# Layer-0 edge distance norm computed per block inside the gather pass instead of over full-width arrays in the following phase

A Trainium2 kernel in raw Bass, reviewed for correctness before it was run.

## The reference

~~~python
import numpy as np
import jax
import jax.numpy as jnp
def _softmax(x, axis=-1):
    return jax.nn.softmax(x, axis=axis)
def _gelu(x):
    return jax.nn.gelu(x, approximate=True)
def _silu(x):
    return jax.nn.silu(x)
def _sigmoid(x):
    return jax.nn.sigmoid(x)
def _layernorm(x, axis=-1, eps=1e-05):
    m = jnp.mean(x, axis=axis, keepdims=True)
    v = jnp.var(x, axis=axis, keepdims=True)
    return (x - m) / jnp.sqrt(v + eps)
def _scatter_add(tgt, idx, src, axis=0):
    return tgt.at[idx].add(src)
def _segment_sum(src, seg, n):
    return jax.ops.segment_sum(src, seg, n)
kernel_name = 'mk_gnn_preln_d2_gnn_r8_2175cc'
def setup_inputs(seed: int=0):
    np.random.seed(seed)
    _w = jnp.asarray
    def _rec_inputs():
        import jax
        import jax.numpy as jnp
        _gk = jax.random.key(seed)
        x = -4.176e-05 + 0.08273 * jax.random.normal(jax.random.fold_in(_gk, 1), (12500, 64), jnp.float32)
        _s = jax.random.randint(jax.random.fold_in(_gk, 2), (200000,), 0, 12500, jnp.int32)
        _d = jax.random.randint(jax.random.fold_in(_gk, 3), (200000,), 0, 12500, jnp.int32)
        _loop = jnp.arange(12500, dtype=jnp.int32)
        src = jnp.concatenate([_s, _d, _loop])
        dst = jnp.concatenate([_d, _s, _loop])
        _o = jnp.argsort(dst, stable=True)
        src = src[_o]
        dst = dst[_o]
        edge_attr_4 = 0.000398945 + 1.00003 * jax.random.normal(jax.random.fold_in(_gk, 11), (412500, 4), jnp.float32)
        return (x, src, dst, edge_attr_4)
    x, src, dst, edge_attr_4 = _rec_inputs()
    def _L0_gnn_setup():
        import jax, jax.numpy as jnp
        import numpy as np
        MIN_NORM = 1e-15
        C = 1.0
        ALPHA = 0.2
        def artanh(x):
            x = jnp.clip(x, -1.0 + 1e-07, 1.0 - 1e-07)
            return 0.5 * (jnp.log1p(x) - jnp.log1p(-x))
        def _norm(x):
            return jnp.maximum(jnp.linalg.norm(x, axis=-1, keepdims=True), MIN_NORM)
        def mobius_matvec(m, x, c):
            sqrt_c = jnp.sqrt(c)
            x_norm = _norm(x)
            mx = x @ m.T
            mx_norm = _norm(mx)
            res = jnp.tanh(mx_norm / x_norm * artanh(sqrt_c * x_norm)) * mx / (mx_norm * sqrt_c)
            return jnp.where(jnp.all(mx == 0, axis=-1, keepdims=True), 0.0, res)
        def mobius_add(x, y, c):
            x2 = jnp.sum(x * x, -1, keepdims=True)
            y2 = jnp.sum(y * y, -1, keepdims=True)
            xy = jnp.sum(x * y, -1, keepdims=True)
            num = (1 + 2 * c * xy + c * y2) * x + (1 - c * x2) * y
            denom = 1 + 2 * c * xy + c * c * x2 * y2
            return num / jnp.maximum(denom, MIN_NORM)
        def sqdist(p1, p2, c):
            sqrt_c = jnp.sqrt(c)
            d = artanh(sqrt_c * jnp.linalg.norm(mobius_add(-p1, p2, c), axis=-1)) * 2.0 / sqrt_c
            return d * d
        def logmap0(p, c):
            sqrt_c = jnp.sqrt(c)
            p_norm = _norm(p)
            return p / p_norm / sqrt_c * artanh(sqrt_c * p_norm)
        def expmap0(u, c):
            sqrt_c = jnp.sqrt(c)
            u_norm = _norm(u)
            return jnp.tanh(sqrt_c * u_norm) * u / (sqrt_c * u_norm)
        def proj(x, c):
            norm = _norm(x)
            maxnorm = (1.0 - 0.004) / jnp.sqrt(c)
            return jnp.where(norm > maxnorm, x / norm * maxnorm, x)
        N, E, D_IN, D_OUT = (6250, 150000, 64, 64)
        key = jax.random.key(seed)
        k1, k2, k3, k4 = jax.random.split(key, 4)
        u = 0.1 * jax.random.normal(k1, (N, D_IN), jnp.float32)
        x = proj(expmap0(u, C), C)
        row = jnp.concatenate([jnp.arange(N, dtype=jnp.int32), jax.random.randint(k2, (E - N,), 0, N, dtype=jnp.int32)])
        col = jax.random.randint(k3, (E,), 0, N, dtype=jnp.int32)
        edge = jnp.stack([row, col])
        limit = float(np.sqrt(2.0) * np.sqrt(6.0 / (D_IN + D_OUT)))
        weight = jax.random.uniform(k4, (D_OUT, D_IN), jnp.float32, -limit, limit)
        return {'input': x, 'edge': edge, 'weight': weight}
    _L0_gnn_all = _L0_gnn_setup()
    _L0_gnn_in = {k: v for k, v in _L0_gnn_all.items() if k in ('weight',)}
    del _L0_gnn_all
    def _L1_gnn_setup():
        import jax, jax.numpy as jnp
        import numpy as np
        EPS = 1e-05
        def _bn_relu(x, gamma, beta):
            mu = jnp.mean(x, axis=0)
            var = jnp.mean((x - mu) ** 2, axis=0)
            return jax.nn.relu(gamma * (x - mu) / jnp.sqrt(var + EPS) + beta)
        key = jax.random.key(seed)
        ks = jax.random.split(key, 12)
        N, E, D, DE = (12500, 200000, 64, 4)
        h = jax.random.normal(ks[0], (N, D), dtype=jnp.float32)
        edge_index = jax.random.randint(ks[1], (2, E), 0, N, dtype=jnp.int64)
        edge_attr = jax.random.normal(ks[2], (E, DE), dtype=jnp.float32)
        def lin(k, fin, fout):
            s = 1.0 / np.sqrt(fin)
            kw, kb = jax.random.split(k)
            W = jax.random.uniform(kw, (fin, fout), minval=-s, maxval=s, dtype=jnp.float32)
            b = jax.random.uniform(kb, (fout,), minval=-s, maxval=s, dtype=jnp.float32)
            return (W, b)
        Wm1, bm1 = lin(ks[3], 2 * D + DE, D)
        Wm2, bm2 = lin(ks[4], D, D)
        Wu1, bu1 = lin(ks[5], 2 * D, D)
        Wu2, bu2 = lin(ks[6], D, D)
        ones = jnp.ones((D,), jnp.float32)
        zeros = jnp.zeros((D,), jnp.float32)
        return {'h': h, 'edge_index': edge_index, 'edge_attr': edge_attr, 'Wm1': Wm1, 'bm1': bm1, 'gm1': ones, 'betm1': zeros, 'Wm2': Wm2, 'bm2': bm2, 'gm2': ones, 'betm2': zeros, 'Wu1': Wu1, 'bu1': bu1, 'gu1': ones, 'betu1': zeros, 'Wu2': Wu2, 'bu2': bu2, 'gu2': ones, 'betu2': zeros}
    _L1_gnn_all = _L1_gnn_setup()
    _L1_gnn_in = {k: v for k, v in _L1_gnn_all.items() if k in ('Wm1', 'bm1', 'gm1', 'betm1', 'Wm2', 'bm2', 'gm2', 'betm2', 'Wu1', 'bu1', 'gu1', 'betu1', 'Wu2', 'bu2', 'gu2', 'betu2')}
    del _L1_gnn_all
    return {'x': x, 'src': src, 'dst': dst, 'edge_attr_4': edge_attr_4, 'L0_gnn_weight': _L0_gnn_in['weight'], 'L1_gnn_Wm1': _L1_gnn_in['Wm1'], 'L1_gnn_bm1': _L1_gnn_in['bm1'], 'L1_gnn_gm1': _L1_gnn_in['gm1'], 'L1_gnn_betm1': _L1_gnn_in['betm1'], 'L1_gnn_Wm2': _L1_gnn_in['Wm2'], 'L1_gnn_bm2': _L1_gnn_in['bm2'], 'L1_gnn_gm2': _L1_gnn_in['gm2'], 'L1_gnn_betm2': _L1_gnn_in['betm2'], 'L1_gnn_Wu1': _L1_gnn_in['Wu1'], 'L1_gnn_bu1': _L1_gnn_in['bu1'], 'L1_gnn_gu1': _L1_gnn_in['gu1'], 'L1_gnn_betu1': _L1_gnn_in['betu1'], 'L1_gnn_Wu2': _L1_gnn_in['Wu2'], 'L1_gnn_bu2': _L1_gnn_in['bu2'], 'L1_gnn_gu2': _L1_gnn_in['gu2'], 'L1_gnn_betu2': _L1_gnn_in['betu2']}
def reference(x, src, dst, edge_attr_4, L0_gnn_weight, L1_gnn_Wm1, L1_gnn_bm1, L1_gnn_gm1, L1_gnn_betm1, L1_gnn_Wm2, L1_gnn_bm2, L1_gnn_gm2, L1_gnn_betm2, L1_gnn_Wu1, L1_gnn_bu1, L1_gnn_gu1, L1_gnn_betu1, L1_gnn_Wu2, L1_gnn_bu2, L1_gnn_gu2, L1_gnn_betu2):
    import jax
    import jax.numpy as jnp
    def _L0_gnn_ref(input, edge, weight):
        import jax, jax.numpy as jnp
        import numpy as np
        MIN_NORM = 1e-15
        C = 1.0
        ALPHA = 0.2
        def artanh(x):
            x = jnp.clip(x, -1.0 + 1e-07, 1.0 - 1e-07)
            return 0.5 * (jnp.log1p(x) - jnp.log1p(-x))
        def _norm(x):
            return jnp.maximum(jnp.linalg.norm(x, axis=-1, keepdims=True), MIN_NORM)
        def mobius_matvec(m, x, c):
            sqrt_c = jnp.sqrt(c)
            x_norm = _norm(x)
            mx = x @ m.T
            mx_norm = _norm(mx)
            res = jnp.tanh(mx_norm / x_norm * artanh(sqrt_c * x_norm)) * mx / (mx_norm * sqrt_c)
            return jnp.where(jnp.all(mx == 0, axis=-1, keepdims=True), 0.0, res)
        def mobius_add(x, y, c):
            x2 = jnp.sum(x * x, -1, keepdims=True)
            y2 = jnp.sum(y * y, -1, keepdims=True)
            xy = jnp.sum(x * y, -1, keepdims=True)
            num = (1 + 2 * c * xy + c * y2) * x + (1 - c * x2) * y
            denom = 1 + 2 * c * xy + c * c * x2 * y2
            return num / jnp.maximum(denom, MIN_NORM)
        def sqdist(p1, p2, c):
            sqrt_c = jnp.sqrt(c)
            d = artanh(sqrt_c * jnp.linalg.norm(mobius_add(-p1, p2, c), axis=-1)) * 2.0 / sqrt_c
            return d * d
        def logmap0(p, c):
            sqrt_c = jnp.sqrt(c)
            p_norm = _norm(p)
            return p / p_norm / sqrt_c * artanh(sqrt_c * p_norm)
        def expmap0(u, c):
            sqrt_c = jnp.sqrt(c)
            u_norm = _norm(u)
            return jnp.tanh(sqrt_c * u_norm) * u / (sqrt_c * u_norm)
        def proj(x, c):
            norm = _norm(x)
            maxnorm = (1.0 - 0.004) / jnp.sqrt(c)
            return jnp.where(norm > maxnorm, x / norm * maxnorm, x)
        N = input.shape[0]
        h = mobius_matvec(weight, input, C)
        dist = sqdist(h[edge[0]], h[edge[1]], C)[None, :]
        edge_h = C / (C + dist)
        h_e = logmap0(h, C)
        edge_h_e = logmap0(edge_h, C)[0]
        edge_e = jnp.exp(-jax.nn.leaky_relu(edge_h_e, ALPHA))
        e_rowsum = jax.ops.segment_sum(edge_e, edge[0], num_segments=N)[:, None]
        h_prime = jax.ops.segment_sum(edge_e[:, None] * h_e[edge[1]], edge[0], num_segments=N)
        out = jax.nn.elu(h_prime / e_rowsum)
        return proj(expmap0(out, C), C)
    def _L1_gnn_ref(h, edge_index, edge_attr, Wm1, bm1, gm1, betm1, Wm2, bm2, gm2, betm2, Wu1, bu1, gu1, betu1, Wu2, bu2, gu2, betu2):
        import jax, jax.numpy as jnp
        import numpy as np
        EPS = 1e-05
        def _bn_relu(x, gamma, beta):
            mu = jnp.mean(x, axis=0)
            var = jnp.mean((x - mu) ** 2, axis=0)
            return jax.nn.relu(gamma * (x - mu) / jnp.sqrt(var + EPS) + beta)
        N = h.shape[0]
        src = edge_index[0]
        dst = edge_index[1]
        x = jnp.concatenate([h[src], h[dst], edge_attr], axis=-1)
        x = _bn_relu(x @ Wm1 + bm1, gm1, betm1)
        msg = _bn_relu(x @ Wm2 + bm2, gm2, betm2)
        aggr = jax.ops.segment_sum(msg, src, num_segments=N)
        u = jnp.concatenate([h, aggr], axis=-1)
        u = _bn_relu(u @ Wu1 + bu1, gu1, betu1)
        out = _bn_relu(u @ Wu2 + bu2, gu2, betu2)
        return out
    edge_index = jnp.stack([src, dst])
    h = jnp.maximum(_layernorm(x, axis=-1), 0.0)
    x = x + _L0_gnn_ref(h, edge_index, L0_gnn_weight)
    h = jnp.maximum(_layernorm(x, axis=-1), 0.0)
    x = x + _L1_gnn_ref(h, edge_index, edge_attr_4, L1_gnn_Wm1, L1_gnn_bm1, L1_gnn_gm1, L1_gnn_betm1, L1_gnn_Wm2, L1_gnn_bm2, L1_gnn_gm2, L1_gnn_betm2, L1_gnn_Wu1, L1_gnn_bu1, L1_gnn_gu1, L1_gnn_betu1, L1_gnn_Wu2, L1_gnn_bu2, L1_gnn_gu2, L1_gnn_betu2)
    return x
_drawn_inputs = setup_inputs
def setup_inputs(seed=0):
    import zlib
    import numpy as np
    out = dict(_drawn_inputs(seed))
    spreads = {'L1_gnn_gm1': (1.0, 0.2),
     'L1_gnn_betm1': (0.0, 0.1),
     'L1_gnn_gm2': (1.0, 0.2),
     'L1_gnn_betm2': (0.0, 0.1),
     'L1_gnn_gu1': (1.0, 0.2),
     'L1_gnn_betu1': (0.0, 0.1),
     'L1_gnn_gu2': (1.0, 0.2),
     'L1_gnn_betu2': (0.0, 0.1)}
    factors = {}
    for name, (base, spread) in spreads.items():
        noise = np.random.default_rng([zlib.crc32(name.encode()), seed]).standard_normal(out[name].shape)
        drawn = base * np.exp(spread * noise) if base else spread * noise
        out[name] = jnp.asarray(drawn.astype(out[name].dtype))
    for name, factor in factors.items():
        out[name] = (out[name] * factor).astype(out[name].dtype)
    return out
~~~

## The kernel before

This version passed the check below.

Parts that the change does not touch are left out, as marked.

~~~python
from contextlib import ExitStack
import numpy as np
import concourse.bass as bass
from concourse import mybir
F32 = mybir.dt.float32
BF16 = mybir.dt.bfloat16
I32 = mybir.dt.int32
ALU = mybir.AluOpType
ACT = mybir.ActivationFunctionType
AX = mybir.AxisListType.X
ds = bass.ds
P = 128
N, D, E = 12500, 64, 412500
NCH = -(-N // P)
NC = NCH + 1
NFAKE = NCH * P
NROW = NC * P
COLS = 3224
LASTE = E - (P - 1) * COLS
UNIT = 31
RB = 4 * UNIT
NRB = COLS // RB
PIECE = COLS // 4
REC = 8
TB = 16
NBLK = -(-(COLS + 2 * NC) // TB)
NBLK += NBLK % 2
NT = NBLK * TB
SLOTS = NT * P
NPR = NT // 2
TCOL = -(-NPR // P)
ROW = 68
INVLAM, SQ, LAM, REAL = D, D + 1, D + 2, D + 3
NIT = 7
CPI = NCH // NIT
AGW = D + 1
EPS = 1e-5
BIG = 28900
CLIP = float(np.float32(1.0 - 1e-7))
MAXNORM = 1.0 - 0.004
assert COLS == NRB * RB and NCH == NIT * CPI
def build(nc, x, src, dst, attr, w0t, wm1, bm1, gm1, betm1, wm2, bm2, gm2, betm2,
          wu1, bu1, gu1, betu1, wu2, bu2, gu2, betu2, out):
    ctx = ExitStack()
    dram = lambda name, shape, dt: nc.dram_tensor(name, shape, dt, kind="Internal").ap()
# ... lines 46 to 52 left out
    with ctx:
        def sb(name, shape, dt=F32):
            return ctx.enter_context(nc.sbuf_tensor(name, shape, dt))
        phase_sems = []
        def sem(name):
            s = nc.alloc_semaphore(name)
# ... lines 59 to 65 left out
        X = sb("X", [P, NCH, D])
        HA = sb("HA", [P, NC * (D + AGW)])
        HB = HA[:, 0:NC * D]
        AG = HA[:, NC * D:NC * (D + AGW)]
# ... lines 70 to 86 left out
        ps = ctx.enter_context(nc.psum_tensor("ps", [P, 4096], F32))
        passed = {e: nc.alloc_semaphore(f"passed_{e}") for e in ("v", "a", "p", "t", "s")}
        def hold(eng, who, s, value):
            eng.wait_ge(s, value)
            eng.sem_inc(passed[who], 1)
        def chain(eng, s, loop=False):
            k = [0]
            def link(ins):
                k[0] += 1
                ins.then_inc(s, 1)
                eng.wait_ge(s, k[0])
            def done():
                eng.wait_ge(s, k[0])
                eng.sem_inc(s, -k[0])
# ... lines 101 to 109 left out
        with nc.Block() as block:
# ... lines 111 to 127 left out
            def _(v):
                v.memset(X[:, :, :], 0.0).then_inc(s_c, 1)
                v.memset(HB[:, :], 0.0).then_inc(s_c, 1)
                v.memset(AG[:, :], 0.0).then_inc(s_c, 1)
                v.wait_ge(s_p, 10)
                v.tensor_copy(iota_f[:, :], iota_i[:, :]).then_inc(s_c, 1)
# ... lines 134 to 174 left out
        TMP = AG[:, 0:NCH * D].rearrange("p (c d) -> p c d", d=D)
        MX = take(NCH * D)
        ROWS = take(NC * ROW).rearrange("p (c w) -> p c w", w=ROW)
# ... lines 178 to 180 left out
        sv = [take(NC) for _ in range(12)]
        s_v, s_a, s_t, s_w, s_st = (sem(f"n0_{k}") for k in "vatws")
        g_in, g_tr, g_cp, g_mm, g_out = (sem(f"n0g_{k}") for k in ("in", "tr", "cp", "mm", "out"))
        NPAIR = CPI // 2
# ... lines 185 to 187 left out
        with nc.Block() as block:
# ... lines 189 to 197 left out
            def _(v):
                link, k = chain(v, s_v)
                v.memset(wblk, 0.0).then_inc(s_w, 1)
                link(v.memset(ROWS, 0.0))
                layernorm(v, link, XN, VA, TMP)
                v.wait_ge(s_a, 1)
                layernorm_end(v, link, VA, RT, T1)
                assert k[0] == 14
                link(v.tensor_tensor(TMP, H3, H3, ALU.mult))
                link(v.tensor_reduce(T1, TMP, AX, ALU.add))
                link(v.tensor_scalar(T1, T1, 1e-30, None, ALU.max))
                with v.Fori(0, NIT) as i:
                    v.tensor_copy(stage, HB[:, ds(i * (CPI * D), CPI * D)]).then_inc(g_in, 1)
                    hold(v, "v", g_mm, i + 1)
                    v.tensor_copy(MX[:, ds(i * (CPI * D), CPI * D)], ps[:, 1024:1024 + CPI * D]).then_inc(g_out, 1)
                v.wait_ge(g_out, NIT)
                link(v.tensor_tensor(TMP, M3, M3, ALU.mult))
                link(v.tensor_reduce(T2, TMP, AX, ALU.add))
                link(v.tensor_scalar(T2, T2, 1e-30, None, ALU.max))
                v.wait_ge(s_a, 3)
                refine(v, link, XN, T1, RC)
                refine(v, link, MN, T2, RC)
                link(v.tensor_scalar(RT, XN, CLIP, None, ALU.min))
                v.wait_ge(s_a, 5)
                artanh_finish(v, link, RT, LP, LM, SE, T1, T2, AT)
                assert k[0] == 44, k
                link(v.reciprocal(RC, XN))
                link(v.tensor_tensor(RC, RC, MN, ALU.mult))
                link(v.tensor_tensor(RC, RC, AT, ALU.mult))
                v.wait_ge(s_a, 6)
                link(v.reciprocal(T2, MN))
                link(v.tensor_tensor(T1, T1, T2, ALU.mult))
                link(v.tensor_tensor(M3, M3, bcast(T1, D), ALU.mult))
                link(v.tensor_copy(ROWS[:, 0:NCH, 0:D], M3))
                link(v.tensor_tensor(TMP, M3, M3, ALU.mult))
                link(v.tensor_reduce(VA, TMP, AX, ALU.add))
                link(v.tensor_copy(ROWS[:, 0:NCH, SQ], VA))
                link(v.tensor_scalar(T1, VA, 1e-30, None, ALU.max))
                v.wait_ge(s_a, 7)
                refine(v, link, HN, T1, RC)
                link(v.tensor_scalar(RT, HN, CLIP, None, ALU.min))
                v.wait_ge(s_a, 9)
                artanh_finish(v, link, RT, LP, LM, SE, T1, T2, AT)
                assert k[0] == 75, k
                link(v.reciprocal(T1, HN))
                link(v.tensor_tensor(T1, T1, AT, ALU.mult))
                link(v.reciprocal(T2, T1))
                link(v.tensor_scalar(RC, padrow[:, :], -1.0, 1.0, ALU.mult, ALU.add))
                link(v.tensor_tensor(ROWS[:, 0:NCH, LAM], T1, RC, ALU.mult))
                link(v.tensor_tensor(ROWS[:, 0:NCH, INVLAM], T2, RC, ALU.mult))
                link(v.tensor_copy(ROWS[:, 0:NCH, REAL], RC))
                assert k[0] == 82, k
            @block.scalar
            def _(a):
# ... lines 252 to 270 left out
            def _(t):
                t.wait_ge(s_st, 32)
                with t.Fori(0, NIT) as i:
# ... lines 274 to 278 left out
                    for q in range(NPAIR):
                        m = t.matmul(ps[:, 1024 + q * P:1024 + (q + 1) * P], hT[:, q * P:(q + 1) * P], wblk,
                                     start=True, stop=True)
                    m.then_inc(g_mm, 1)
        end_phase()
        top[0] = 0
        s_i = HB[:, 0:COLS].bitcast(I32)
        d_i = AG[:, 0:COLS].bitcast(I32)
        S = AG[:, COLS:COLS + COLS // 2].bitcast(BF16)
        K3 = 3
        at = [COLS]
        def behind(words, dt=F32):
            a = HB[:, at[0]:at[0] + words]
            at[0] += words
            assert at[0] <= NC * D
            return a if dt == F32 else a.bitcast(dt)
        Sblk = behind(RB // 2, BF16)
# ... lines 296 to 299 left out
        SL = take(COLS // 2, BF16)
# ... lines 301 to 306 left out
        CD = 58
# ... lines 308 to 318 left out
        UPR = RB // UNIT
        s_v, s_cnt, s_cntd, s_tot, s_mm, s_pool, s_ld, s_bl, s_rk, s_clr, s_blank, s_ids, s_init = (
            sem(f"so_{k}") for k in ("v", "cnt", "cntd", "tot", "mm", "pool", "ld", "bl", "rk", "clr", "blank", "ids", "init"))
        s_cnta, s_over = sem("so_cnta"), sem("so_over")
        s_r, s_p, s_q = (sem(f"so_{k}") for k in ("chain", "pos", "step"))
        att_in = [sem(f"so_att{b}") for b in range(2)]
        st_rdy = [sem(f"so_stage{b}") for b in range(2)]
        scat = [sem(f"so_scatter{b}") for b in range(2)]
        sc_free = [sem(f"so_free{b}") for b in range(2)]
        assert NRB % 2 == 0 and LASTE > (NRB - 2) * RB
        def att_count(r):
            return 32 * (r // 2 + 1) + (16 if r * RB < LASTE < (r + 1) * RB else 0)
        with nc.Block() as block:
            @block.sync
            def _(sp):
# ... lines 334 to 345 left out
                for r in range(NRB):
                    if r >= 2:
                        sp.wait_ge(st_rdy[1], 4 * (UPR // 2) * (r - 1))
                    c0, b = r * RB, r % 2
                    n = max(min(RB, LASTE - c0), 0)
                    sp.dma_start(attb[b][0:P - 1, :], attr[0:(P - 1) * COLS, :].rearrange("(p j) w -> p j w", p=P - 1)[
                        :, c0:c0 + RB, :].rearrange("p j w -> p (j w)")).then_inc(att_in[b], 16)
# ... lines 353 to 361 left out
            def _(v):
                link, k = chain(v, s_v)
                link(v.memset(s_i, NFAKE))
                link(v.memset(d_i, N))
# ... lines 366 to 380 left out
                with v.Fori(0, CD) as c:
                    v.tensor_scalar(junk_b, S, iota_f[:, ds(c, 1)], None, ALU.is_equal, ALU.add,
                                    accum_out=cnt[:, ds(c, 1)]).then_inc(s_cnt, 1)
                    v.wait_ge(s_cnt, 1)
                    v.sem_inc(s_cnt, -1)
# ... lines 386 to 392 left out
                TOT, PRE = ps[:, 0:NC], ps[:, 512:512 + NC]
# ... lines 394 to 405 left out
                for c in range(TCOL):
                    last = v.tensor_scalar(junk[:, c * NC:(c + 1) * NC], incl, tgrid[:, c:c + 1], None,
                                           ALU.is_le, ALU.add, accum_out=idc[:, c:c + 1])
                link(last)
                link(v.tensor_scalar(idc_i, idc, float(NC - 1), None, ALU.min))
                assert k[0] == 11
                with v.Fori(0, NRB) as r:
                    link, done = chain(v, s_r, loop=True)
                    v.tensor_copy(Sblk, S[:, ds(r * RB, RB)]).then_inc(s_p, 1)
                    for q in range(K3):
# ... lines 416 to 418 left out
                    with v.Fori(0, NC // K3) as c:
# ... lines 420 to 422 left out
                        for q in range(K3):
                            v.wait_ge(s_q, q + 1)
                            v.tensor_tensor_scan(scn[q], ind[q], ind[q], cur[:, ds(c * K3 + q, 1)], ALU.add, ALU.max
                                                 ).then_inc(s_q, 1)
                        for q in range(K3):
# ... lines 428 to 444 left out
                    link(v.tensor_copy(s_i[:, ds(r * RB, RB)], pj))
                    done()
                    v.sem_inc(s_rk, 1)
            @block.tensor
            def _(t):
                t.wait_ge(s_cntd, 1)
                t.wait_ge(s_pool, 2)
                t.matmul(ps[:, 0:NC], ones[:, :], cnt, start=True, stop=True).then_inc(s_mm, 1)
                t.matmul(ps[:, 512:512 + NC], tri, cnt, start=True, stop=True).then_inc(s_mm, 1)
            @block.scalar
            def _(a):
# ... lines 456 to 458 left out
                with a.Fori(0, NC - CD) as c:
                    a.activation(junk_a, S, ACT.Sign, bias=nthr[:, ds(c + (CD - 1), 1)],
                                 accum_out=over[:, ds(c + (CD - 1), 1)]).then_inc(s_cnta, 1)
                    a.wait_ge(s_cnta, 1)
                    a.sem_inc(s_cnta, -1)
# ... lines 464 to 517 left out
        OTP = ps[:, 0:1024].bitcast(BF16)
        XS = ps[:, 1024:2048].rearrange("p (t d) -> p t d", d=D)
        XSF = ps[:, 1024:2048]
        X2 = ps[:, 2048:2048 + 3 * TB]
        RECT = ps[:, 2560:2560 + P]
        E1P = ps[:, 3072:4096]
# ... lines 524 to 578 left out
            t.sem_inc(q_used, 1)
        def copy_onehots(a, q, k):
            hold(a, "a", q.ot_done, k + 1)
            hold(a, "a", q.xs_done, k + 1)
            for n in range(2):
                last = a.activation(q.OT[:, n * 1024:(n + 1) * 1024], OTP[:, n * 1024:(n + 1) * 1024], ACT.Copy)
            last.then_inc(q.ot_cp, 1)
        def src_rows(t, q, k, table, squares=None):
            hold(t, "t", q.ot_cp, k + 2)
            hold(t, "t", q.xs_free, k + 1)
            for n in range(TB):
                if n == 0:
                    chunks = chunks_of(t, k * (TB // 2))
                c = chunks[n // 2]
                lhsT = q.OT[:, n * P:(n + 1) * P]
                for s in range(3):
                    m = t.matmul(XSF[:, n * D:(n + 1) * D], lhsT, table[:, ds(c * (3 * D) + s * D, D)],
                                 start=(s == 0), stop=(s == 2))
                if squares is not None:
                    m = t.matmul(X2[:, n * 3:n * 3 + 3], lhsT, squares[:, ds(c * 3, 3)], start=True, stop=True)
            m.then_inc(q.xs_done, 1)
        end_phase()
        top[0] = 0
        T0 = take(NC * 3 * D // 2 + 8, BF16)[:, 0:NC * 3 * D]
        T0q = T0.rearrange("p (c q d) -> p c q d", q=3, d=D)
        T2 = take((NC * 3 + 1) // 2, BF16)[:, 0:NC * 3]
        T2q = T2.rearrange("p (c q d) -> p c q d", q=3, d=1)
        mark0 = top[0]
        R0 = take(NC * ROW).rearrange("p (c w) -> p c w", w=ROW)
        R0t = AG[:, 0:NC * D].rearrange("p (c d) -> p c d", d=D)
        q2t = take(NC).unsqueeze(2)
        s_v, s_in = sem("t0_v"), sem("t0_in")
        with nc.Block() as block:
            @block.sync
            def _(sp):
                sp.dma_start(R0, h0_d.rearrange("(c p) w -> p c w", p=P)).then_inc(s_in, 16)
                sp.wait_ge(s_in, 16)
            @block.vector
            def _(v):
                link, k = chain(v, s_v)
                v.wait_ge(s_in, 16)
                piece3(v, link, R0[:, :, 0:D], R0t, T0q)
                piece3(v, link, R0[:, :, SQ:SQ + 1], q2t, T2q)
        end_phase()
        top[0] = mark0
        XY, X2a, VAL, LAMA = [take(NT) for _ in range(4)]
        mark0 = top[0]
        q0 = Pass("l0", ROW)
        prod = HB[:, NT:NT + TB * D]
        pr = prod.rearrange("p (t d) -> p t d", d=D)
        R2, Y2 = HB[:, 0:NT], AG[:, 0:NT]
        s_e = sem("l0_e")
        with nc.Block() as block:
            @block.sync
            def _(sp):
                load_records(sp, q0)
            @block.gpsimd
            def _(gp):
                gathers(gp, q0, h0_d)
            @block.scalar
            def _(a):
                for b in range(2):
                    a.sem_inc(q0.stored[b], 1)
                a.sem_inc(q0.ot_cp, 1)
                indices(a, q0, 0, 0)
                with a.Fori(0, NBLK // 2) as i:
                    for b in range(2):
                        k = i * 2 + b
                        indices(a, q0, 1 - b, i + b)
                        copy_onehots(a, q0, k)
                        hold(a, "a", q0.gath[b], i * (16 * TB) + 16 * TB)
                        a.dma_start(rows_d[ds(k, 1), :, :].rearrange("k p w -> p (k w)"), q0.G[b]
                                    ).then_inc(q0.stored[b], 16)
                for b in range(2):
                    a.wait_ge(q0.stored[b], 1 + 8 * NBLK)
            @block.tensor
            def _(t):
                for b in range(2):
                    t.sem_inc(q0.ot_used[b], 1)
                t.sem_inc(q0.xs_done, 1)
                with t.Fori(0, NBLK // 2) as i:
                    for b in range(2):
                        k = i * 2 + b
                        turn_onehots(t, q0, b, i, k)
                        src_rows(t, q0, k, T0, T2)
            @block.vector
            def _(v):
                for b in range(2):
                    v.sem_inc(q0.g_free[b], 1)
                v.sem_inc(q0.xs_free, 1)
                onehots(v, q0, 0, 0)
                with v.Fori(0, NBLK // 2) as i:
                    for b in range(2):
                        k = i * 2 + b
                        G3 = q0.G[b].rearrange("p (t w) -> p t w", w=ROW)
                        onehots(v, q0, 1 - b, i + b)
                        hold(v, "v", q0.gath[b], i * (16 * TB) + 16 * TB)
                        hold(v, "v", q0.xs_done, k + 2)
                        v.tensor_tensor(pr, XS, G3[:, :, 0:D], ALU.mult).then_inc(s_e, 1)
                        v.tensor_copy(VAL[:, ds(k * TB, TB)], G3[:, :, REAL]).then_inc(s_e, 1)
                        v.tensor_copy(Y2[:, ds(k * TB, TB)], G3[:, :, SQ]).then_inc(s_e, 1)
                        v.tensor_copy(LAMA[:, ds(k * TB, TB)], G3[:, :, LAM]).then_inc(s_e, 1)
                        v.wait_ge(s_e, 4)
                        v.sem_inc(q0.g_free[b], 1)
                        v.tensor_reduce(X2a[:, ds(k * TB, TB)], X2.rearrange("p (t q) -> p t q", q=3), AX, ALU.add
                                        ).then_inc(s_e, 1)
                        v.tensor_reduce(XY[:, ds(k * TB, TB)], pr, AX, ALU.add).then_inc(s_e, 1)
                        v.wait_ge(s_e, 5)
                        v.sem_inc(q0.xs_free, 1)
                        v.wait_ge(s_e, 6)
                        v.sem_inc(s_e, -6)
        end_phase()
        top[0] = 0
        W1, W2 = take(NT), take(NT)
        top[0] = mark0
        W3 = take(NT)
        ssq, pn, lp, lm, se, t1, t2, at_ = [take(1) for _ in range(8)]
        s_m, s_v, s_a, s_t = sem("w_m"), sem("w_v"), sem("w_a"), sem("w_t")
        with nc.Block() as block:
            @block.vector
            def _(v):
                link, k = chain(v, s_m)
                link(v.tensor_scalar(W1, XY, -2.0, 1.0, ALU.mult, ALU.add))
                link(v.tensor_tensor(W2, W1, Y2, ALU.add))
                link(v.tensor_tensor(W3, X2a, Y2, ALU.mult))
                link(v.tensor_tensor(W3, W3, W1, ALU.add))
                link(v.tensor_scalar(W3, W3, 1e-15, None, ALU.max))
                link(v.reciprocal(W3, W3))
                link(v.tensor_scalar(R2, X2a, -1.0, 1.0, ALU.mult, ALU.add))
                link(v.tensor_tensor(W1, W2, R2, ALU.mult))
                link(v.tensor_tensor(W1, W1, XY, ALU.mult))
                link(v.tensor_tensor(W2, W2, W2, ALU.mult))
                link(v.tensor_tensor(W2, W2, X2a, ALU.mult))
                link(v.tensor_tensor(R2, R2, R2, ALU.mult))
                link(v.tensor_tensor(R2, R2, Y2, ALU.mult))
                link(v.tensor_tensor(W2, W2, R2, ALU.add))
                link(v.scalar_tensor_tensor(out=R2, in0=W1, scalar=-2.0, in1=W2, op0=ALU.mult, op1=ALU.add))
                link(v.tensor_tensor(R2, R2, W3, ALU.mult))
                link(v.tensor_tensor(R2, R2, W3, ALU.mult))
                link, k = chain(v, s_v)
                link(v.tensor_scalar(R2, R2, 1e-35, 1.0, ALU.max, ALU.min))
                v.wait_ge(s_a, 1)
                refine(v, link, W1, R2, W2)
                link(v.tensor_scalar(R2, W1, CLIP, None, ALU.min))
                v.wait_ge(s_a, 3)
                link(v.tensor_tensor(W1, W1, W2, ALU.subtract))
                link(v.tensor_tensor(W1, W1, W1, ALU.mult))
                link(v.tensor_scalar(W1, W1, 1.0, None, ALU.add))
                link(v.reciprocal(W1, W1))
                link(v.tensor_tensor(R2, W1, VAL, ALU.mult))
                v.wait_ge(s_t, 1)
                link(v.tensor_scalar(ssq, ps[:, 0:1], 1e-30, None, ALU.max))
                v.wait_ge(s_a, 5)
                refine(v, link, pn, ssq, t2)
                link(v.tensor_scalar(t1, pn, CLIP, None, ALU.min))
                link(v.tensor_copy(ssq, t1))
                v.wait_ge(s_a, 7)
                artanh_finish(v, link, ssq, lp, lm, se, t1, t2, at_)
                link(v.reciprocal(t1, pn))
                link(v.tensor_tensor(t1, t1, at_, ALU.mult))
                link(v.tensor_scalar(R2, R2, t1, None, ALU.mult))
                link(v.tensor_scalar(W1, R2, 0.2, None, ALU.mult))
                link(v.tensor_tensor(R2, R2, W1, ALU.max))
                assert k[0] == 38
                link(v.memset(AG, 0.0))
                v.wait_ge(s_a, 8)
                link(v.tensor_tensor(R2, R2, LAMA, ALU.mult))
            @block.scalar
            def _(a):
                a.wait_ge(s_v, 1)
                a.activation(W1, R2, ACT.Sqrt).then_inc(s_a, 1)
                a.wait_ge(s_v, 6)
                a.activation(W1, R2, ACT.Ln, bias=1.0).then_inc(s_a, 1)
                a.activation(W2, R2, ACT.Ln, bias=1.0, scale=-1.0).then_inc(s_a, 1)
                a.wait_ge(s_v, 11)
                a.activation(W2, R2, ACT.Square, accum_out=ssq).then_inc(s_a, 1)
                a.wait_ge(s_v, 12)
                a.activation(pn, ssq, ACT.Sqrt).then_inc(s_a, 1)
                a.wait_ge(s_v, 18)
                a.activation(lp, ssq, ACT.Ln, bias=1.0).then_inc(s_a, 1)
                a.activation(lm, ssq, ACT.Ln, bias=1.0, scale=-1.0).then_inc(s_a, 1)
                a.wait_ge(s_v, 38)
                a.activation(R2, R2, ACT.Exp, scale=-1.0).then_inc(s_a, 1)
            @block.tensor
            def _(t):
                t.wait_ge(s_a, 4)
                t.matmul(ps[:, 0:1], ones[:, :], ssq, start=True, stop=True).then_inc(s_t, 1)
        class Sums:
            def __init__(self, name, width):
                self.mm_start = 0
                self.AG2 = take(NC * width)
                self.rec = [take(TB * REC) for _ in range(2)]
                self.O = [take(TB * P) for _ in range(2)]
                two = lambda k: [sem(f"{name}_{k}{b}") for b in range(2)]
                self.inn, self.oh, self.mm, self.freed = (two(k) for k in ("in", "oh", "mm", "free"))
                self.add = sem(f"{name}_add")
        def add_sums(v, q, b, i, k, width, stride, base):
            chunks = chunks_of(v, k * (TB // 2))
            for n in range(TB // 2):
                if n % (TB // 4) == 0:
                    hold(v, "v", q.mm[b], i * 2 + (q.mm_start + 1 + n // (TB // 4)))
                if n >= 2:
                    v.wait_ge(q.add, n - 1)
                o = (q.AG2 if n % 2 else AG)[:, ds(chunks[n] * width, width)]
                c0 = base + n // (TB // 4) * 512 + n % (TB // 4) * stride
                v.tensor_tensor(o, o, ps[:, c0:c0 + width], ALU.add).then_inc(q.add, 1)
            v.wait_ge(q.add, TB // 2)
            v.sem_inc(q.add, -(TB // 2))
            v.sem_inc(q.freed[b], 1)
        end_phase()
        top[0] = 0
        u0 = Sums("u0", AGW)
        u0.mm_start = 2
        G0 = [take(TB * ROW + P - ROW) for _ in range(4)]
        rec4 = [take(TB * REC) for _ in range(4)]
        in4 = [sem(f"u0_in4{g}") for g in range(4)]
        s_clr = sem("u0_clr")
        wl = [take(TB) for _ in range(2)]
        w_in = [sem(f"u0_w{b}") for b in range(2)]
        POOL0 = 5
        def each_block(eng, body):
            with eng.Fori(0, NBLK // 4) as i:
                for g in range(4):
                    body(g, i)
            for g in range(NBLK % 4):
                body(g, NBLK // 4)
        def weighted_onehots(eng, who, g, i, tiles):
# ... lines 806 to 812 left out
        with nc.Block() as block:
# ... lines 814 to 817 left out
            def _(a):
                def weights(g, i):
                    hold(a, "a", u0.mm[g % 2], i * 4 + (2 + g // 2 * 2))
                    a.activation(wl[g % 2], R2[:, ds(i * (4 * TB) + g * TB, TB)], ACT.Copy).then_inc(w_in[g % 2], 1)
                each_block(a, weights)
            @block.sync
# ... lines 824 to 872 left out
        U = take(NCH * D).rearrange("p (c d) -> p c d", d=D)
        V = take(NCH * D).rearrange("p (c d) -> p c d", d=D)
        un, sc, t1, mean, var, rt = [take(NCH) for _ in range(6)]
        s_v, s_a = sem("m_v"), sem("m_a")
        with nc.Block() as block:
            @block.vector
            def _(v):
                link, k = chain(v, s_v)
                link(v.tensor_tensor(AG, AG, u0.AG2, ALU.add))
                A3 = AG[:, 0:NCH * AGW].rearrange("p (c d) -> p c d", d=AGW)
                link(v.tensor_tensor(t1, A3[:, :, D], padrow[:, :], ALU.add))
                link(v.reciprocal(t1, t1))
                link(v.tensor_tensor(U, A3[:, :, 0:D], bcast(t1, D), ALU.mult))
                link(v.tensor_scalar(V, U, 0.0, None, ALU.min))
                v.wait_ge(s_a, 1)
                link(v.scalar_tensor_tensor(out=U, in0=U, scalar=0.0, in1=V, op0=ALU.max, op1=ALU.add))
                link(v.tensor_scalar(U, U, -1.0, None, ALU.add))
                link(v.tensor_tensor(V, U, U, ALU.mult))
                link(v.tensor_reduce(un, V, AX, ALU.add))
                link(v.tensor_scalar(un, un, 1e-30, None, ALU.max))
                v.wait_ge(s_a, 2)
                refine(v, link, rt, un, t1)
                link(v.tensor_copy(un, rt))
                v.wait_ge(s_a, 3)
                link(v.tensor_scalar(sc, sc, MAXNORM, None, ALU.min))
                link(v.reciprocal(t1, un))
                link(v.tensor_tensor(sc, sc, t1, ALU.mult))
                link(v.tensor_tensor(U, U, bcast(sc, D), ALU.mult))
                link(v.tensor_tensor(X[:, :, :], X[:, :, :], U, ALU.add))
                layernorm(v, link, mean, var, V)
                assert k[0] == 26
                v.wait_ge(s_a, 4)
                layernorm_end(v, link, var, rt, t1)
# ... lines 906 to 923 left out
        SA, SB = take(CPI * D), take(CPI * D)
# ... lines 925 to 927 left out
        PAB = ps[:, 1024:1024 + CPI * 2 * D].rearrange("p (c w) -> p c w", w=2 * D)
        W = CPI * D
        with nc.Block() as block:
            @block.sync
            def _(sp):
# ... lines 933 to 939 left out
                sp.dma_start(b_d.rearrange("(c p) d -> p c d", p=P),
                             AG[:, 0:NC * D].rearrange("p (c d) -> p c d", d=D)).then_inc(s_bd, 16)
                sp.wait_ge(s_bd, 16)
            @block.vector
            def _(v):
                v.memset(wab, 0.0).then_inc(s_w, 1)
                v.memset(AG[:, NCH * D:NC * D], 0.0).then_inc(s_w, 1)
                v.memset(T1[:, NCH * 3 * D:NC * 3 * D], 0.0).then_inc(s_w, 1)
                v.wait_ge(s_wd, 80)
                with v.Fori(0, NIT) as i:
                    v.tensor_copy(stage, HB[:, ds(i * W, W)]).then_inc(g_in, 1)
                    hold(v, "v", g_mm, i + 1)
                    link, done = chain(v, g_sp, loop=True)
                    link(v.tensor_copy(SB3, PAB[:, :, D:2 * D]))
                    link(v.tensor_copy(AG[:, ds(i * W, W)], SB))
                    link(v.tensor_tensor(SA3, PAB[:, :, 0:D], bm1b.unsqueeze(1).to_broadcast([P, CPI, D]), ALU.add))
                    piece3(v, link, SA3, SB3, T1[:, ds(i * (CPI * 3 * D), CPI * 3 * D)].rearrange(
                        "p (c q d) -> p c q d", q=3, d=D))
                    done()
                v.sem_inc(g_end, 1)
            @block.scalar
# ... lines 961 to 965 left out
            def _(t):
                t.wait_ge(s_wd, 80)
                with t.Fori(0, NIT) as i:
# ... lines 969 to 973 left out
                    for q in range(NPAIR):
                        m = t.matmul(ps[:, 1024 + q * 2 * P:1024 + (q + 1) * 2 * P], hT[:, q * P:(q + 1) * P], wab,
                                     start=True, stop=True)
                    m.then_inc(g_mm, 1)
        end_phase()
        top[0] = mark1
        q1 = Pass("l1", D)
        SUM = [take(TB * D) for _ in range(2)]
        E1 = [take(TB * D) for _ in range(2)]
        watt = take(TB // 2 * P)
        recT = take(P)
        stats = AG[:, 0:NBLK * 12]
        s_w, s_wd, s_sum, s_rt, s_rcp, s_bn, e_done, e_cp = (sem(f"l1_{k}") for k in
            ("w", "wd", "sum", "rt", "rcp", "bn", "edone", "ecp"))
# ... lines 988 to 990 left out
        with nc.Block() as block:
# ... lines 992 to 1002 left out
            def _(a):
# ... lines 1004 to 1025 left out
                indices(a, q1, 0, NBLK // 2)
                block_of(1, NBLK // 2 - 1, NBLK - 1, last=True)
                for b in range(2):
                    a.wait_ge(e_st[b], 1 + 8 * NBLK)
            @block.tensor
            def _(t):
# ... lines 1032 to 1039 left out
                def first_product(b, k):
                    hold(t, "t", s_sum, k + 1)
                    hold(t, "t", s_rcp, k + 1)
                    for p in range(TB // 2):
                        o = E1P[:, p * P:(p + 1) * P]
                        t.matmul(o, SUM[b][:, p * P:(p + 1) * P], ident[:, :], start=True, stop=False)
                        m = t.matmul(o, watt[:, p * P:(p + 1) * P], recT, start=False, stop=True)
                    m.then_inc(e_done, 1)
                def step(b, i, k):
# ... lines 1049 to 1095 left out
        NPAD = SLOTS - E
        scale1, shift1, scale2, shift2, zpad = [sb(n, [P, 1]) for n in ("scale1", "shift1", "scale2", "shift2", "zpad")]
        w2blk = sb("w2blk", [P, P])
        def batchnorm_edges(name, gamma, beta, scale, shift, bias=None, pad_of=None):
            top[0] = mark1
            mv, sums, g, be, bi, t1, t2 = take(2), take(2), take(1), take(1), take(1), take(1), take(1)
            yp, t3 = take(2), take(1)
            s_v, s_a, s_t, s_d = (sem(f"{name}_{k}") for k in "vatd")
            with nc.Block() as block:
                @block.sync
# ... lines 1106 to 1112 left out
                def _(t):
                    t.wait_ge(s_v, 5)
                    t.matmul(ps[:, 0:2], fold[:, :], sums, start=True, stop=True).then_inc(s_t, 1)
                    if pad_of is not None:
                        t.matmul(ps[:, 512:513], w2blk[:, :], pad_of[:, :], start=True, stop=True).then_inc(s_t, 1)
                @block.scalar
                def _(a):
# ... lines 1120 to 1125 left out
                def _(v):
                    link, k = chain(v, s_v)
                    link(v.bn_aggr(mv, stats))
                    link(v.tensor_tensor(t1, mv[:, 0:1], mv[:, 0:1], ALU.mult))
# ... lines 1130 to 1132 left out
                    link(v.tensor_scalar(sums[:, 1:2], t1, part, None, ALU.mult))
                    v.wait_ge(s_t, 1)
                    link(v.tensor_copy(sums, ps[:, 0:2]))
                    if pad_of is not None:
                        v.wait_ge(s_t, 2)
                        link(v.tensor_copy(yp[:, 0:1], ps[:, 512:513]))
                        link(v.tensor_tensor(yp[:, 1:2], yp[:, 0:1], yp[:, 0:1], ALU.mult))
# ... lines 1140 to 1145 left out
                    link(v.tensor_tensor(t2, sums[:, 1:2], t1, ALU.subtract))
                    link(v.tensor_scalar(t2, t2, 0.0, None, ALU.max))
                    link(v.tensor_scalar(t2, t2, EPS, None, ALU.add))
                    v.wait_ge(s_d, 96 if bias is not None else 64)
# ... lines 1150 to 1154 left out
                    refine(v, link, t3, t2, t1)
                    link(v.reciprocal(t2, t3))
                    link(v.tensor_tensor(scale, g, t2, ALU.mult))
                    link(v.tensor_tensor(t1, sums[:, 0:1], bi, ALU.subtract))
                    link(v.tensor_tensor(t1, t1, scale, ALU.mult))
                    link(v.tensor_tensor(shift, be, t1, ALU.subtract))
                    link(v.memset(yp, 0.0))
                    assert k[0] == 25
        batchnorm_edges("bn1", gm1, betm1, scale1[:, :], shift1[:, :])
        end_phase()
        top[0] = mark1
        E1 = [take(TB * D) for _ in range(2)]
        Z = [take(TB * D) for _ in range(2)]
# ... lines 1168 to 1229 left out
        Z = [take(TB * D) for _ in range(2)]
        MSG = [take(TB * D) for _ in range(2)]
        s_v, s_t = sem("v_v"), sem("v_t")
        v_z, v_y, u1_msg = ([sem(f"v_{k}{b}") for b in range(2)] for k in ("z", "y", "msg"))
        YP = [ps[:, b * 1024:(b + 1) * 1024] for b in range(2)]
        with nc.Block() as block:
            @block.tensor
            def _(t):
                t.wait_ge(s_v, 2)
                t.matmul(ps[:, 0:P], ones[:, :], t2m, start=True, stop=True)
                t.matmul(ps[:, 512:512 + P], ones[:, :], w2s, start=True, stop=True).then_inc(s_t, 1)
            @block.vector
            def _(v):
                link, k = chain(v, s_v)
                link(v.tensor_scalar(t2m, ident[:, :], scale2[:, :], None, ALU.mult))
                link(v.tensor_scalar(w2s, ident[:, :], shift2[:, :], None, ALU.mult))
                v.wait_ge(s_t, 1)
                link(v.tensor_tensor(w2s, w2blk[:, :], ps[:, 0:P], ALU.mult))
                link(v.memset(ones_b, 1.0))
# ... lines 1249 to 1258 left out
        AGS = [2048, 3072]
# ... lines 1260 to 1384 left out
        W = CPI * P
        WD = CPI * D
# ... lines 1387 to 1398 left out
        with nc.Block() as block:
# ... lines 1400 to 1408 left out
            def _(v):
                for z in (wu1p, wu2p, colp):
                    v.memset(z, 0.0).then_inc(s_w, 1)
                v.tensor_tensor(AG[:, 0:NC * D], AG[:, 0:NC * D], u1.AG2, ALU.add).then_inc(s_w, 1)
                v.wait_ge(s_w, 4)
                with v.Fori(0, NIT) as i:
# ... lines 1415 to 1447 left out
        with nc.Block() as block:
            @block.scalar
            def _(a):
                with a.Fori(0, NIT) as i:
                    a.activation(stage, Y1[:, ds(i * W, W)], ACT.Relu, bias=sh1, scale=sc1).then_inc(f_z, 1)
                    hold(a, "a", f_mm, i + 1)
                    a.activation(Y2[:, ds(i * W, W)], ps[:, 0:W], ACT.Identity, bias=colp[:, 1:2]).then_inc(f_y, 1)
                a.wait_ge(s_v, 3)
                a.activation(t3, t1, ACT.Sqrt).then_inc(s_a, 1)
# ... lines 1457 to 1471 left out
        with nc.Block() as block:
            @block.scalar
            def _(a):
                with a.Fori(0, NIT) as i:
                    a.activation(stage, Y2[:, ds(i * W, W)], ACT.Relu, bias=sh2, scale=sc2).then_inc(f_z, 1)
                    hold(a, "a", f_add, i + 1)
            @block.tensor
# ... lines 1479 to 1485 left out
            def _(v):
                XF = X[:, :, :].rearrange("p c d -> p (c d)")
# ... lines 1488 to 1499 left out
_INS = ['x', 'src', 'dst', 'edge_attr_4', 'L0_gnn_weight',
# ... lines 1501 to 1503 left out
def kernel(**inputs):
# ... lines 1505 to 1510 left out
    for name in _INS:
# ... lines 1512 to 1516 left out
        args.append(nc.dram_tensor(f"in_{name}_dram", a.shape, _mybir.dt.from_np(a.dtype), kind="ExternalInput").ap())
    args.append(nc.dram_tensor("out_0_dram", (N, D), _mybir.dt.float32, kind="ExternalOutput").ap())
# ... lines 1519 to 1522 left out
~~~

## The change

The Möbius-difference norm of each edge needs only x·y, |x|² and |y|², and the gather pass already produces these one block of 16 tiles at a time. The change evaluates the squared norm on `[P, TB]` scratch as soon as a block's three values exist, and writes only the clamped result into `R2`. The full-width arrays `XY`, `X2a`, `Y2` and `W3` go away, together with the 18 full-width vector operations that opened the weight phase. The weight phase then starts directly at the square root, with its semaphore thresholds lowered by one.

~~~diff
--- before.py
+++ after.py
@@ -620,15 +620,37 @@
                 piece3(v, link, R0[:, :, 0:D], R0t, T0q)
                 piece3(v, link, R0[:, :, SQ:SQ + 1], q2t, T2q)
         end_phase()
         top[0] = mark0
-        XY, X2a, VAL, LAMA = [take(NT) for _ in range(4)]
+        VAL, LAMA = [take(NT) for _ in range(2)]
         mark0 = top[0]
         q0 = Pass("l0", ROW)
         prod = HB[:, NT:NT + TB * D]
         pr = prod.rearrange("p (t d) -> p t d", d=D)
-        R2, Y2 = HB[:, 0:NT], AG[:, 0:NT]
-        s_e = sem("l0_e")
+        R2 = HB[:, 0:NT]
+        xy, x2, y2, w1, w2, w3, r2 = [take(TB) for _ in range(7)]
+        s_e, s_n = sem("l0_e"), sem("l0_norm")
+        def distance_norm(v, out_):
+            link, done = chain(v, s_n, loop=True)
+            link(v.tensor_scalar(w1, xy, -2.0, 1.0, ALU.mult, ALU.add))
+            link(v.tensor_tensor(w2, w1, y2, ALU.add))
+            link(v.tensor_tensor(w3, x2, y2, ALU.mult))
+            link(v.tensor_tensor(w3, w3, w1, ALU.add))
+            link(v.tensor_scalar(w3, w3, 1e-15, None, ALU.max))
+            link(v.reciprocal(w3, w3))
+            link(v.tensor_scalar(r2, x2, -1.0, 1.0, ALU.mult, ALU.add))
+            link(v.tensor_tensor(w1, w2, r2, ALU.mult))
+            link(v.tensor_tensor(w1, w1, xy, ALU.mult))
+            link(v.tensor_tensor(w2, w2, w2, ALU.mult))
+            link(v.tensor_tensor(w2, w2, x2, ALU.mult))
+            link(v.tensor_tensor(r2, r2, r2, ALU.mult))
+            link(v.tensor_tensor(r2, r2, y2, ALU.mult))
+            link(v.tensor_tensor(w2, w2, r2, ALU.add))
+            link(v.scalar_tensor_tensor(out=r2, in0=w1, scalar=-2.0, in1=w2, op0=ALU.mult, op1=ALU.add))
+            link(v.tensor_tensor(r2, r2, w3, ALU.mult))
+            link(v.tensor_tensor(r2, r2, w3, ALU.mult))
+            link(v.tensor_scalar(out_, r2, 1e-35, 1.0, ALU.max, ALU.min))
+            done()
         with nc.Block() as block:
             @block.sync
             def _(sp):
                 load_records(sp, q0)
@@ -675,49 +697,30 @@
                         hold(v, "v", q0.gath[b], i * (16 * TB) + 16 * TB)
                         hold(v, "v", q0.xs_done, k + 2)
                         v.tensor_tensor(pr, XS, G3[:, :, 0:D], ALU.mult).then_inc(s_e, 1)
                         v.tensor_copy(VAL[:, ds(k * TB, TB)], G3[:, :, REAL]).then_inc(s_e, 1)
-                        v.tensor_copy(Y2[:, ds(k * TB, TB)], G3[:, :, SQ]).then_inc(s_e, 1)
+                        v.tensor_copy(y2, G3[:, :, SQ]).then_inc(s_e, 1)
                         v.tensor_copy(LAMA[:, ds(k * TB, TB)], G3[:, :, LAM]).then_inc(s_e, 1)
                         v.wait_ge(s_e, 4)
                         v.sem_inc(q0.g_free[b], 1)
-                        v.tensor_reduce(X2a[:, ds(k * TB, TB)], X2.rearrange("p (t q) -> p t q", q=3), AX, ALU.add
+                        v.tensor_reduce(x2, X2.rearrange("p (t q) -> p t q", q=3), AX, ALU.add
                                         ).then_inc(s_e, 1)
-                        v.tensor_reduce(XY[:, ds(k * TB, TB)], pr, AX, ALU.add).then_inc(s_e, 1)
+                        v.tensor_reduce(xy, pr, AX, ALU.add).then_inc(s_e, 1)
                         v.wait_ge(s_e, 5)
                         v.sem_inc(q0.xs_free, 1)
                         v.wait_ge(s_e, 6)
                         v.sem_inc(s_e, -6)
+                        distance_norm(v, R2[:, ds(k * TB, TB)])
         end_phase()
         top[0] = 0
         W1, W2 = take(NT), take(NT)
         top[0] = mark0
-        W3 = take(NT)
         ssq, pn, lp, lm, se, t1, t2, at_ = [take(1) for _ in range(8)]
-        s_m, s_v, s_a, s_t = sem("w_m"), sem("w_v"), sem("w_a"), sem("w_t")
+        s_v, s_a, s_t = sem("w_v"), sem("w_a"), sem("w_t")
         with nc.Block() as block:
             @block.vector
             def _(v):
-                link, k = chain(v, s_m)
-                link(v.tensor_scalar(W1, XY, -2.0, 1.0, ALU.mult, ALU.add))
-                link(v.tensor_tensor(W2, W1, Y2, ALU.add))
-                link(v.tensor_tensor(W3, X2a, Y2, ALU.mult))
-                link(v.tensor_tensor(W3, W3, W1, ALU.add))
-                link(v.tensor_scalar(W3, W3, 1e-15, None, ALU.max))
-                link(v.reciprocal(W3, W3))
-                link(v.tensor_scalar(R2, X2a, -1.0, 1.0, ALU.mult, ALU.add))
-                link(v.tensor_tensor(W1, W2, R2, ALU.mult))
-                link(v.tensor_tensor(W1, W1, XY, ALU.mult))
-                link(v.tensor_tensor(W2, W2, W2, ALU.mult))
-                link(v.tensor_tensor(W2, W2, X2a, ALU.mult))
-                link(v.tensor_tensor(R2, R2, R2, ALU.mult))
-                link(v.tensor_tensor(R2, R2, Y2, ALU.mult))
-                link(v.tensor_tensor(W2, W2, R2, ALU.add))
-                link(v.scalar_tensor_tensor(out=R2, in0=W1, scalar=-2.0, in1=W2, op0=ALU.mult, op1=ALU.add))
-                link(v.tensor_tensor(R2, R2, W3, ALU.mult))
-                link(v.tensor_tensor(R2, R2, W3, ALU.mult))
                 link, k = chain(v, s_v)
-                link(v.tensor_scalar(R2, R2, 1e-35, 1.0, ALU.max, ALU.min))
                 v.wait_ge(s_a, 1)
                 refine(v, link, W1, R2, W2)
                 link(v.tensor_scalar(R2, W1, CLIP, None, ALU.min))
                 v.wait_ge(s_a, 3)
@@ -738,27 +741,26 @@
                 link(v.tensor_tensor(t1, t1, at_, ALU.mult))
                 link(v.tensor_scalar(R2, R2, t1, None, ALU.mult))
                 link(v.tensor_scalar(W1, R2, 0.2, None, ALU.mult))
                 link(v.tensor_tensor(R2, R2, W1, ALU.max))
-                assert k[0] == 38
+                assert k[0] == 37
                 link(v.memset(AG, 0.0))
                 v.wait_ge(s_a, 8)
                 link(v.tensor_tensor(R2, R2, LAMA, ALU.mult))
             @block.scalar
             def _(a):
-                a.wait_ge(s_v, 1)
                 a.activation(W1, R2, ACT.Sqrt).then_inc(s_a, 1)
-                a.wait_ge(s_v, 6)
+                a.wait_ge(s_v, 5)
                 a.activation(W1, R2, ACT.Ln, bias=1.0).then_inc(s_a, 1)
                 a.activation(W2, R2, ACT.Ln, bias=1.0, scale=-1.0).then_inc(s_a, 1)
+                a.wait_ge(s_v, 10)
+                a.activation(W2, R2, ACT.Square, accum_out=ssq).then_inc(s_a, 1)
                 a.wait_ge(s_v, 11)
-                a.activation(W2, R2, ACT.Square, accum_out=ssq).then_inc(s_a, 1)
-                a.wait_ge(s_v, 12)
                 a.activation(pn, ssq, ACT.Sqrt).then_inc(s_a, 1)
-                a.wait_ge(s_v, 18)
+                a.wait_ge(s_v, 17)
                 a.activation(lp, ssq, ACT.Ln, bias=1.0).then_inc(s_a, 1)
                 a.activation(lm, ssq, ACT.Ln, bias=1.0, scale=-1.0).then_inc(s_a, 1)
-                a.wait_ge(s_v, 38)
+                a.wait_ge(s_v, 37)
                 a.activation(R2, R2, ACT.Exp, scale=-1.0).then_inc(s_a, 1)
             @block.tensor
             def _(t):
                 t.wait_ge(s_a, 4)
~~~

## The check

The check is the build for the chip, then a run in the instruction-level simulator with its race detector on. The run must end, and the outputs must be finite and agree with the reference within bounds. The ways it can end:

A. it passes
B. a data race: two accesses to the same memory (SBUF, PSUM or DRAM) that nothing orders, a PSUM bank conflict among them
C. a semaphore race: a wait that different increments can meet, or an increment or clear that is not ordered with a wait and can change what the wait sees
D. deadlock or hang: instructions wait on each other for ever, whether the build finds the cycle, the simulator stops, or the run times out
E. NaN or inf turns up in an output or on the way
F. wrong values: finite, but they differ from the reference by more than the check allows
G. a read of memory that was never written or still holds another tile's data, or an access out of bounds
H. the build refuses the kernel: no space, an operand or instruction that the hardware rules do not allow, or a check of the builder such as low-precision accumulation
I. the chip stops the program with an error

## The review, before the run

**Scratch reuse across blocks (least trusted).** `xy, x2, y2, w1, w2, w3, r2` are single-buffered and serve both `b` values on every trip. Only VectorE writes or reads them.
- Inputs: `y2` is among the first four `s_e` increments, `x2` is the fifth and `xy` the sixth. `v.wait_ge(s_e, 6)` precedes `distance_norm`, so all three have landed. The Trainium skill's VectorE page says the pipeline drain does not make a same-engine read-after-write safe, so this wait is needed, and it is there.
- Inside, `link` waits after every instruction (`eng.wait_ge(s, k[0])`), so each of the 18 steps sees its predecessor.
- The last readers of `xy`, `x2` and `y2` are steps 9, 11 and 13. All are waited for before the next block's `tensor_copy(y2, …)`.

**Semaphore `s_n`.** Each call makes 18 increments and waits for 1 to 18. `done()` then waits for 18 and subtracts 18. The value is 0 at entry for both `b` and on every trip. One engine increments, waits and subtracts, as `s_e` and the loop chain on `s_r` already do.

**`R2` written one phase earlier.** `R2` is `HB[:, 0:NT]`.
- NC = 99, so HB has 6336 columns. NBLK = 214 and NT = 3424. `prod` occupies 3424 to 4448, with no overlap.
- Blocks 0 to 213 write 16 columns each, which covers all 3424, so no unwritten column reaches Sqrt.
- The sort's `s_i` lived here, but an `end_phase()` and the whole table phase lie between.
- A hidden user of HB in `Pass` or `chunks_of` is the remaining suspicion. `chunks_of` also runs in the u0 phase while `R2` is live there, so its table is not in these columns. The existing `prod` buffer also sits in HB.

**ScalarE starts without a wait.** `a.activation(W1, R2, ACT.Sqrt)` now opens its block. It reads `R2` from the previous phase and writes over T0, which TensorE read there.
- The phase boundary must order both. The old code already relied on it, because VectorE wrote `W3` over `q0.G`, whose last stores only ScalarE had waited for.
- A later phase likewise opens with `a.activation(stage, Y1[...])…then_inc(f_z, 1)`.
- VectorE's last `R2` write is waited for in `done()`. Every `xs_done` was also waited for on VectorE.

**Thresholds on `s_v`.** The old value 6 was the clamp, four `refine` links and the CLIP minimum. Without the clamp:
- the CLIP minimum is 5;
- five more links give 10, which gates Square;
- the `ssq` clamp is 11;
- refine, minimum and copy give 17;
- `artanh_finish` (15 links, from the n0 asserts) gives 32, and five more give 37.

The waits 5, 10, 11, 17 and 37 and the assert all match. Increments on `s_a` still number 8, and waits 1, 3, 5, 7 and 8 are unchanged. VectorE's first step waits for `s_a` 1, which now depends on nothing, so there is no cycle.

**Handshakes.** `g_free` and `xs_free` are still incremented after `s_e` 4 and 5, before the new arithmetic. PSUM `X2` is released only after its reduce. The longer vector step only delays its partners.

**Space.** T0 and T2 end at word 9661. `W1` and `W2` need 6848 words from 0, so they do not reach `VAL`. The pass region shrinks by 6848 words and grows by 112. One semaphore is added here and one is dropped later.

**Shapes and names.** `G3[:, :, SQ]`, both reduces and the scratch are all `[P, 16]`, at partition 0 in float32. The later `Y2` is indexed up to 12544 columns, so it must be another definition.

**Numerics.** The same 18 operations run in the same order with the same constants. Padding slots get the same values as before and are still masked by `VAL`. `refine` uses `W2` only as scratch: the `pn` call passes an unwritten `t2` in that place.

Chances: A 93%, B 2%, C 1%, D 1%, E 0.5%, F 1%, G 0.5%, H 1%, I 0%.
Forecast: A.

## The result

The version passed the check.

## Which parts matter

Each of these was run through the same check:

- the change without its part at lines 690 to 696 (from `end_phase()`) of the kernel before: produced NaN or inf ("NonfiniteError: big has 17388 nonfinite elements, 3.9673992406542054%")
- the change without its part at lines 742 to 760 (from `assert k[0] == 38`) of the kernel before: was refused by the build ("AssertionError:  /   line 1522, in kernel: build(nc, *args) /   line 720, in build: @block.vector")

## Why

**Coverage of `R2`.** ScalarE's opening `a.activation(W1, R2, ACT.Sqrt)` reads all of `HB[:, 0:NT]`. NBLK is 214 and TB is 16. The added call writes `R2[:, ds(k * TB, TB)]` for k from 0 to 213, which is exactly NT = 3424 columns.

The run without the part at lines 690 to 696 leaves that call out, since the part inserts it ahead of `end_phase()`. The wide preamble is gone as well, so nothing computes `R2`, and the run produced "17388 nonfinite elements". That count at the reported percentage gives 438272 elements, which is 128 × 3424, the size of `R2`, `W1` or `W2`. The message does not say which instruction was caught, nor what HB then held. It does show that no earlier content of those columns serves in place of the call.

**Scratch shared by all blocks.** `xy`, `x2`, `y2` and the four work vectors have one copy each for both values of `b`. VectorE alone touches them. `v.wait_ge(s_e, 6)` covers all three inputs before the call.

Inside the call, `link` waits after every step. `done()` waits for 18 and takes 18 off, so `s_n` is 0 again before the next block. Leaving out `done()` would let the next block's waits for 1 to 18 pass on old counts. That slip was not run.

**Thresholds on `s_v`.** The clamp was the first of the old links, so every later position drops by one. The asserts of the first phase give four links for `refine` and fifteen for `artanh_finish`. The new positions are 5 for the CLIP minimum, 10 for the `VAL` product, 11 for the `ssq` clamp, 17 for the copy and 37 for the last maximum.

The run that kept the part at lines 742 to 760 kept `assert k[0] == 38` and was refused with an AssertionError under `@block.vector`. That fits a chain that now reaches 37.

The same part holds the ScalarE waits, and the assert hides what they would have done. By the code, the old `a.wait_ge(s_v, 1)` stands before Sqrt, which makes the first `s_a` increment. VectorE's first instruction in the phase is `v.wait_ge(s_a, 1)`, ahead of every link. Each would wait for the other.

The old `a.wait_ge(s_v, 6)` would be just as bad. It precedes the two Ln steps that bring `s_a` to 3, while VectorE waits for 3 after link 5 and before link 6. The old value 38 on Exp would be met late, by the memset of AG. None of these was run.

**Phase boundary.** Sqrt has no wait of its own now. It reads what VectorE wrote in the phase before and overwrites T0, which TensorE read there. VectorE waits for its own writes in `done()`, and for every source product through `hold(v, "v", q0.xs_done, k + 2)`. The rest is the boundary's work. The pass with the race detector on supports this, but the code of `end_phase()` is among the lines left out.

**Numbers and space.** The 17 steps and the clamp keep their order and constants, and each acts element by element. Cutting the columns into blocks of 16 therefore changes no operation on any element. `W1` and `W2` end at word 6848, below the start of `VAL` at word 9661.

The runs do not test a missing wait inside the pass, a wrong threshold alone, or the boundary alone.

## On a chip

The check says nothing about speed: the wide phase loses 18 instructions of 3424 columns and the pass gains 18 × 214 = 3852 of 16 columns, and the Trainium skill's VectorE page says each SBUF-source instruction pays a fixed extra latency on trn2. It also leaves open how closely the chip's Sqrt and Ln tables follow the simulator; nothing shown compares them for this kernel.

## The review in hindsight

The forecast was right. The step that decided most was the recount of `s_v`: "The waits 5, 10, 11, 17 and 37 and the assert all match." The second run bears out the last of these numbers, since the old assert of 38 was refused.

The coverage step, "Blocks 0 to 213 write 16 columns each, which covers all 3424", named the other thing the phase depends on. The first run shows the cost when the writes are missing.

The review said that VectorE's first step waits for `s_a` 1, "which now depends on nothing, so there is no cycle". That holds because `a.wait_ge(s_v, 1)` was deleted. The review noted that ScalarE now starts without a wait, but did not say that keeping the old line would have closed a cycle.

The boundary was rightly left to lines not printed, with the old code's reliance on it and a later phase's like opening as support.

## What to carry to other kernels

When the first link of a counted chain moves to another phase, recount every wait and assert on that semaphore, and look for a wait that the remaining links can meet only after the waiting engine has moved on. An assert on the link count is worth having: here a stale one stopped the build before any wait could go wrong. When a full-width array is filled block by block in an earlier loop, multiply blocks by width and check that every column is written before the first wide read.
